# A change to a kernel

A Trainium2 kernel in raw Bass. Each change is traced through the code before it is run; then its result is given, and at the end why.

## The inputs

The reference program's inputs, by name, type and shape:

~~~text
L0_attn_x: float32 [16, 512, 128]
L0_attn_W_attn: float32 [384, 128]
L0_attn_W_proj: float32 [128, 128]
L0_ffn_router_w: float32 [128, 8]
L0_ffn_router_b: float32 [8]
L0_ffn_w1: float32 [8, 128, 512]
L0_ffn_b1: float32 [8, 512]
L0_ffn_w2: float32 [8, 512, 128]
L0_ffn_b2: float32 [8, 128]
L1_attn_in_proj_w: float32 [128, 256]
L1_attn_in_proj_b: float32 [256]
L1_attn_conv_w: float32 [128, 1, 3]
L1_attn_conv_b: float32 [128]
L1_attn_logit_a: float32 [128]
L1_attn_ssm_b: float32 [128]
L1_attn_ssm_c: float32 [128]
L1_attn_ssm_d: float32 [128]
L1_attn_out_proj_w: float32 [128, 128]
L1_attn_out_proj_b: float32 [128]
L1_attn_ln_w: float32 [128]
L1_attn_ln_b: float32 [128]
L1_ffn_gate_w: float32 [8, 128]
L1_ffn_rms_w: float32 [128]
L1_ffn_W1: float32 [8, 352, 128]
L1_ffn_W2: float32 [8, 352, 128]
L1_ffn_W3: float32 [8, 128, 352]
~~~

## The kernel

This version passes the check below. Parts that the changes do not touch are left out, as marked.

~~~python
from contextlib import ExitStack
import numpy as np
import concourse.bass as bass
from concourse import mybir
F32 = mybir.dt.float32
BF16 = mybir.dt.bfloat16
F16 = mybir.dt.float16
I32 = mybir.dt.int32
U16 = mybir.dt.uint16
ALU = mybir.AluOpType
ACT = mybir.ActivationFunctionType
AX = mybir.AxisListType.X
P = 128
C = 128
T = 512
NB = 16
TT = T // P
EPS = 1e-5
RMS_EPS = 1e-6
H = 16
D = C // H
G = 4
# ... lines 23 to 28 stand in the diff
E = 8
KTOP = 256
DE = 352
FC = [128, 128, 96]
YP = C + E
def rec_rows(of, parts=8):
# ... lines 35 to 41 stand in the diff
        def sem(name):
            return ctx.enter_context(nc.semaphore(name))
        qop = [sb(f"qop{i}", [P, H, T], BF16) for i in range(2)]
        kop = [sb(f"kop{i}", [P, H, T], BF16) for i in range(2)]
        vaug = [sb(f"vaug{i}", [P, TT, H, 32], F32) for i in range(2)]
        probs = [[sb(f"probs{i}_{j}", [P, HG, W[j]], F32) for j in range(TT)] for i in range(2)]
# ... lines 48 to 54 stand in the diff
        mv = sb("mv", [P, TT, 2], F32)
        veps = sb("veps", [P, TT], F32)
        rstd = sb("rstd", [P, TT], F32)
        mhalf = sb("mhalf", [P, TT], F32)
        zeros = sb("zeros", [P, T], F32)
        warm = sb("warm", [P, 1], F32)
        xn = sb("xn", [P, TT, C], F32)
        xT = sb("xT", [P, T], F32)
        parts = [sb(f"parts{n}", [P, 3, T], BF16) for n in range(2)]
        rest = sb("rest", [P, T], F32)
        mx = sb("mx", [P, TT, HG], F32)
        mhl = sb("mhl", [P, TT, 2, HG], BF16)
        mT = sb("mT", [2 * HG, T], BF16)
# ... lines 68 to 72 left out
        s_first = sem("x_first")
        s_rest = sem("x_rest")
        s_init = [sem(f"init{i}") for i in range(2)]
        s_vzero = sem("vzero")
        s_vinit = sem("vinit")
        s_rows = [sem(f"rows{i}") for i in range(2)]
        s_stat = sem("stat")
        s_rstd = sem("rstd_ready")
        s_xn = sem("xn_ready")
        s_mr = sem("misc_ready")
        s_mf = sem("misc_free")
        s_hi = sem("hi_ready")
        s_mid = sem("mid_ready")
        s_lo = sem("lo_ready")
        s_pw = sem("parts_written")
        s_op = sem("operands")
        s_sr = sem("scores_ready")
        s_su = sem("scores_used")
        s_hl = sem("max_parts")
# ... lines 92 to 97 stand in the diff
        EN = 6
        s_units = []
        for j in range(TT):
            n = [4, 2, 1, 1][j]
            s_units += [(j, h, n) for h in range(0, HG, n)]
        e_units = [(0, 0, 2), (0, 2, 2), (1, 0, 2), (1, 2, 2), (2, 0, 4), (3, 0, 4)]
        ORDER = ["S0", "S1", "E0", "M", "V2", "V3", "E1", "S2", "S3", "E2", "S4", "E3", "S5", "S6", "E4", "S7",
                 "E5", "S8", "V0", "V1", "S9", "S10"]
        REST = 16 * (nb // 2 - 1)
        MISC0 = 4
        MISC = 2 * G
        def use_max(b, st, last):
            if isinstance(b, int) and b == nb:
                return MISC0 - 1 + MISC * (nb - 1) + G
            return MISC0 - 1 + MISC * b + (st if last else (0, 3, 5, 7)[st])
        def use_next(b, k):
            return MISC0 - 1 + MISC * b + (1, 2, 4, 6)[k]
        def there(u):
            return not isinstance(u, int) or 0 <= u < G * nb
        def steps(eng, step, tail):
            def body(n, b, last):
                for st in range(G):
                    step(n, b, st, last)
            for b in range(2):
                body(b, b, False)
            with eng.Fori(1, nb // 2 - 1) as i:
                for n in range(2):
                    body(n, 2 * i + n, False)
            for b in (nb - 2, nb - 1):
                body(b % 2, b, b == nb - 1)
            for st in range(tail):
                step(0, nb, st, True)
        block = ctx.enter_context(nc.Block())
# ... lines 131 to 137 stand in the diff
                sp.wait_ge(s_init[n], 2)
# ... lines 139 to 144 stand in the diff
                u = G * b + st - 1
                if there(u):
                    m, g = (n, st - 1) if st else (1 - n, G - 1)
                    sp.wait_ge(s_mf, use_max(b, st, last) + 1)
                    for a in range(2):
                        sp.dma_start(qop[m][ROW_MAX + a:ROW_MAX + a + 1, HG * g:HG * g + HG, :], mT[HG * a:HG * a + HG])\
                            .then_inc(s_mrow, 16)
                if isinstance(b, int) and b == nb and st == 2:
                    sp.wait_ge(s_inv, 1)
                    sp.dma_start(rec_rows(rec_scr[0:nb - LATE]), sums[0][:]).then_inc(s_rw, 16)
                u = G * b + st - 3
                if there(u):
                    bb, g = (b, st - 3) if st == 3 else (b - 1, st + 1)
                    sp.wait_ge(s_yc, u + 2)
                    sp.dma_start(y_scr[bass.ds(bb, 1), HG * g:HG * g + HG].rearrange("b h r q -> (b h r) q"), ysb[g % 2][:])\
                        .then_inc(s_yw[g % 2], 16)
                if isinstance(b, int) and b == nb - 1 and st == 0:
                    for half in s_yw:
                        sp.wait_ge(half, 16 * 2 * (nb - LATE))
                    sp.dma_start(sums[0][:].rearrange("p (k q) -> p k q", k=2),
                                 kept_sums(y_scr, 0, nb - LATE).rearrange("b (p k) q -> (b p) k q", k=2)).then_inc(s_sum, 16)
# ... lines 166 to 168 left out
        def _(pool):
            pool.memset(mhalf[:], -0.5).then_inc(s_vinit, 1)
            pool.memset(zeros[:], 0.0).then_inc(s_vinit, 1)
            pool.wait_ge(s_vinit, 2)
            def clear_v(n):
                pool.memset(vaug[n][:], 0.0).then_inc(s_vzero, 1)
                pool.wait_ge(s_vzero, n + 1)
                pool.memset(vaug[n][:, :, :, D:2 * D], 1.0).then_inc(s_vinit, 1)
            def keep_part(n, b, s):
                if s == 0 and b >= 2:
                    pool.wait_ge(s_op, 16 * 6 * (b - 1))
                pool.wait_ge(s_lo, 2 * b + s + 1)
                pool.dma_start(qkv_scr[n, s].rearrange("a p q -> p a q"), parts[s][:]).then_inc(s_pw, 16)
            def place(n, b):
                pool.wait_ge(s_pw, 32 * b + 32)
                if b >= 2:
                    pool.wait_ge(s_er, EN * G * (b - 1))
                row = 0
                for k in (3, 2, 1):
                    w = 8 * k
                    q_src = qkv_scr[n, 0, 0:k].rearrange("a (d h) q -> (a d) (h q)", d=D)
                    pool.dma_start(qop[n][row:row + w].rearrange("p h q -> p (h q)"), q_src).then_inc(s_op, 16)
                    k_src = qkv_scr[n, 1, 3 - k].rearrange("(d h) q -> d (h q)", d=D)
# ... lines 192 to 219 stand in the diff
                    pe.wait_ge(s_mf, use)
                for t in range(TT):
                    mm = pe.transpose(psM[:, P * t:P * t + P], xn[:, t], ident[:])
                mm.then_inc(s_mr, 1)
            def project(which, use):
                pe.wait_ge(s_mf, use)
                if which < 2:
                    pe.matmul(psM[:], wT[:, which], xT[:], start=True, stop=True).then_inc(s_mr, 1)
                else:
                    for t in range(TT):
                        mm = pe.matmul(psM[:, P * t:P * t + P], xT[:, P * t:P * t + P], wT[:, 2], start=True, stop=True)
                    mm.then_inc(s_mr, 1)
            x_transposes(0, None)
            for s in range(3):
                if s == 0:
                    pe.wait_ge(s_yc, 1)
                project(s, s + 1)
            def step(n, b, st, last):
                    g = st
                    u_exp = G * b + st - 2
                    m, e = (n, st - 2) if st >= 2 else (1 - n, st + 2)
# ... lines 241 to 247 stand in the diff
                        k = int(what[1:]) if len(what) > 1 else 0
                        if what[0] == "S" and there(G * b):
                            j, h0, nh = s_units[k]
                            w = P * (j + 1)
                            u = UN * g + k
                            bank = psS[u % 2]
                            pe.wait_ge(s_su, UN * G * b + u)
                            out = bank[:, 0:nh * w].rearrange("p (h k) -> p h k", h=nh)
                            pe.matmul(out[:, :, P * j:w], identb[:], maskq[:, 0:nh, :], start=True, stop=False, skip_group_check=True)
                            for h in range(nh):
                                hh = HG * g + h0 + h
                                mm = pe.matmul(out[:, h, :], qop[n][0:96, hh, P * j:P * j + P], kop[n][0:96, hh, 0:w],
                                               start=False, stop=(h == nh - 1), skip_group_check=True)
                            mm.then_inc(s_sr, 1)
                        if what[0] == "E" and there(u_exp):
                            j, h0, nh = e_units[k]
                            u = k
                            bank = psE[u % 2]
                            if k == 0:
                                pe.wait_ge(s_mrow, 32 * (u_exp + 1))
                            per = nh // 2 if j < 3 else 4
# ... lines 269 to 283 stand in the diff
                                mm = pe.matmul(psY[32 * h:32 * h + 32, P * k:T], vaug[m_v][:, k, HG * e_v + h, :], probs[e_v % 2][k][:, h, :],
                                               start=(k == 0), stop=(k == TT - 1), skip_group_check=True)
                            if k == TT - 1:
                                mm.then_inc(s_pv, 1)
                        if what == "S4" and st == 1 and not last:
                            project(1, use_next(b, 2))
                        if what[0] == "M" and there(G * b + st - 1):
                            pe.wait_ge(s_hl, 2 * (G * b + st))
                            pe.wait_ge(s_mf, use_max(b, st, last))
                            for t in range(TT):
                                mm = pe.transpose(psMb[0:2 * HG, P * t:P * t + P],
                                                  mhl[:, t].rearrange("p a h -> p (a h)"), identb[:])
# ... lines 296 to 300 left out
        def _(dve):
            def norm_stats(b):
                for t in range(TT):
                    bn = dve.bn_stats(stats[:, t], x_all[:, bass.ds(TT * b + t, 1), :].rearrange("p a c -> p (a c)"))
# ... lines 305 to 307 left out
                for t in range(TT):
                    bn = dve.bn_aggr(mv[:, t], stats[:, t])
                bn.then_inc(s_stat, 1)
                dve.wait_ge(s_stat, 3 * b + 2)
                dve.tensor_scalar(veps[:], mv[:, :, 1], EPS, None, ALU.add).then_inc(s_stat, 1)
            def norm_apply(b, used):
                dve.wait_ge(s_rstd, b + 1)
                dve.wait_ge(s_mr, used)
                for t in range(TT):
                    i = dve.tensor_scalar(xn[:, t], x_all[:, bass.ds(TT * b + t, 1), :].rearrange("p a c -> p (a c)"),
                                          mv[:, t, 0:1], rstd[:, t:t + 1], ALU.subtract, ALU.mult)
# ... lines 319 to 325 stand in the diff
            dve.tensor_scalar(wT[:, 0], wT[:, 0], D ** -0.5, None, ALU.mult).then_inc(s_yc, 1)
            def split(b, s):
                dve.wait_ge(s_hi, 2 * b + s + 1)
                dve.wait_ge(s_lo, 2 * b + s)
                dve.tensor_tensor(rest[:], psM[:], parts[s][:, 0], ALU.subtract).then_inc(s_mf, 1)
            for s in range(2):
                split(0, s)
            dve.memset(qop[1][:].bitcast(F32), 0.0).then_inc(s_init[1], 1)
            dve.memset(kop[1][:].bitcast(F32), 0.0).then_inc(s_init[1], 1)
            def step(n, b, st, last):
                g = st
                real = there(G * b)
# ... lines 338 to 341 left out
                if real and there(G * b + g - 1):
                    dve.wait_ge(s_hl, 2 * (G * b + g))
                for k in range(UN):
                    if k == 2:
                        if there(G * b + st - 1):
                            dve.wait_ge(s_mr, use_max(b, st, last) + 1)
                            if there(G * b + st - 2):
                                dve.wait_ge(s_mrow, 32 * (G * b + st - 1))
                            dve.tensor_copy(mT[:], psMb[0:2 * HG, 0:T]).then_inc(s_mf, 1)
                        if st == 0 and not last:
                            norm_apply(b + 1, use_max(b, st, last))
                    if real:
# ... lines 354 to 356 left out
                        dve.wait_ge(s_sr, UN * G * b + u + 1)
# ... lines 358 to 361 left out
                if real:
                    dve.wait_ge(s_su, 1 + UN * G * b + UN * (g + 1))
                    if there(G * b + st - 1):
                        dve.wait_ge(s_mr, use_max(b, st, last) + 1)
                    dve.tensor_copy(mhl[:, :, 0], mx[:]).then_inc(s_hl, 1)
                    dve.wait_ge(s_hl, 2 * (G * b + g) + 1)
                    dve.tensor_tensor(mhl[:, :, 1], mx[:], mhl[:, :, 0], ALU.subtract).then_inc(s_hl, 1)
# ... lines 369 to 374 left out
        def _(act):
            def copy_x(use):
                act.wait_ge(s_mr, use + 1)
                act.activation(xT[:], psM[:], ACT.Copy).then_inc(s_mf, 1)
            def hi_part(b, s, use):
                act.wait_ge(s_mr, use + 1)
                act.wait_ge(s_pw, 32 * b)
                act.activation(parts[s][:, 0], psM[:], ACT.Copy).then_inc(s_hi, 1)
            def copy_v(n, use):
                act.wait_ge(s_mr, use + 1)
                act.activation(vaug[n][:, :, :, 0:D], psM[:].rearrange("p (t h d) -> p t h d", t=TT, h=H), ACT.Copy)\
                   .then_inc(s_mf, 1)
# ... lines 387 to 391 left out
            act.activation(warm[:], ident[:, 0:1], ACT.Exp).then_inc(s_ex, 1)
# ... lines 393 to 397 left out
            def step(n, b, st, last):
                u = G * b + st - 2
                if there(u):
                    if there(u - 2):
                        act.wait_ge(s_pv, u - 1)
                    for k in range(EN):
                        j, h0, nh = e_units[k]
                        act.wait_ge(s_er, EN * u + k + 1)
                        bank, pr = psE[k % 2], probs[st % 2][j]
                        if j < 2:
                            src, dst = bank[:, :, 0:W[j]], pr[:, h0:h0 + 2, :]
                        elif j == 2:
                            src, dst = bank[:], pr[:].rearrange("p (a h) q -> p a (h q)", a=2)
                        else:
                            src, dst = bank[:, 0], pr[:].rearrange("p h q -> p (h q)")
                        act.activation(dst, src, ACT.Exp).then_inc(s_ex, 1)
# ... lines 414 to 419 left out
                if not last:
                    if st == 0 and not there(u):
                        copy_x(use_next(b, 0))
                    if st == 0 and isinstance(b, int) and b == 0:
                        for k in range(1, nb // 2):
                            act.dma_start(x_all[:, 2 * TT * k:2 * TT * k + 2 * TT, :], x_in[:, 2 * TT * k:2 * TT * k + 2 * TT, :])\
# ... lines 426 to 435 left out
            copy_y(G * nb - 1, 1)
# ... lines 437 to 444 left out
class Norm:
    OPS = 8
    def __init__(self, sb, tiles=TT, means=1):
# ... lines 448 to 455 left out
    def run(self, dve, groups, s, u, n=0, between=None, eps=EPS):
        base = self.OPS * u
# ... lines 458 to 468 left out
        dve.wait_ge(s, base + 1)
        dve.tensor_tensor(a, me, mo, ALU.subtract).then_inc(s, 1)
# ... lines 471 to 473 left out
        dve.wait_ge(s, base + 4)
# ... lines 475 to 477 left out
        dve.wait_ge(s, base + 6)
        dve.tensor_tensor(var, b, c, ALU.add).then_inc(s, 1)
        fill(3)
        dve.wait_ge(s, base + 7)
# ... lines 482 to 490 left out
def project(nc, x_all, y_scr, rec_scr, shared, w_projT, xbuf, rw, rb, tab, sctab, sc, ident, nb):
    nt = nb * TT
    with ExitStack() as ctx:
        sb = lambda name, shape, dt: ctx.enter_context(nc.sbuf_tensor("pj_" + name, shape, dt))
        sem = lambda name: ctx.enter_context(nc.semaphore("pj_" + name))
        two = lambda name, shape: [sb(f"{name}{i}", shape, F32) for i in range(2)]
        ysb, sums, s_yw, s_sum, s_inv, s_rw, s_sc = shared
# ... lines 498 to 511 left out
        s_w, s_y, s_pr, s_x1, s_chain, s_rs, s_x1st, s_set, s_xn, s_tr, s_xT, s_lr, s_lg, s_c, s_ex = (
# ... lines 513 to 521 left out
        def _(sp):
            def load(n, b):
                one = bass.ds(b, 1)
                sp.dma_start(num[n][:], y_scr[one, :, 0:D, :].rearrange("b h r q -> (b r) h q")).then_inc(s_ld[n], 16)
                src = rec_scr[one].rearrange("b h q -> b (h q)")
                sp.dma_start(rec[n][:], src.rearrange("b (h q) -> b h q", h=H).to_broadcast([D, H, T])).then_inc(s_ld[n], 16)
# ... lines 528 to 531 left out
            sp.dma_start(sums[1][:], kept_sums(y_scr, nb - LATE, nb).rearrange("b h (c q) -> (b h) c q", c=P // LATE // H))\
                .then_inc(s_sum, 16)
            def step(n, s):
                if isinstance(s, int) and s == 3:
                    sp.wait_ge(s_inv, 2)
                    sp.dma_start(rec_rows(rec_scr[nb - LATE:nb], P // LATE), sums[1][:]).then_inc(s_rw, 16)
# ... lines 538 to 562 left out
        def _(pe):
            pe.wait_ge(s_w, 16 * 3)
            def step(n, s):
# ... lines 566 to 580 left out
                if some(s - 2):
                    pe.wait_ge(s_xn, s - 1)
                    for t in range(TT):
                        i = pe.transpose(psX[n][:, P * t:P * t + P], xn[n][:, t], ident[:])
# ... lines 585 to 587 left out
        def _(dve):
            dve.wait_ge(s_w, 16 * 3)
            def step(n, s):
                m = 1 - n
                if some(s):
                    dve.wait_ge(s_pr, s + 1)
                    xb = x_all[:, bass.ds(TT * s, TT), :].rearrange("p t c -> p (t c)")
                    dve.tensor_tensor(xb, psP[n][:], xb, ALU.add).then_inc(s_x1, 1)
                def normalise(t):
                    if some(s - 1):
                        i = dve.tensor_scalar(xn[m][:, t], x_all[:, bass.ds(TT * (s - 1) + t, 1), :].rearrange("p a c -> p (a c)"),
                                              nrm.mean[m][:, t:t + 1], rstd[:, t:t + 1], ALU.subtract, ALU.mult)
# ... lines 600 to 607 left out
                if some(s):
                    nrm.run(dve, [(0, TT, lambda t: x_all[:, bass.ds(TT * s + t, 1), :].rearrange("p a c -> p (a c)"), lambda: (s_x1, s + 1))],
# ... lines 610 to 623 left out
            dve.tensor_tensor(lg[:], lg[:], top[:].unsqueeze(2).to_broadcast([P, nt, E]), ALU.subtract).then_inc(s_c, 1)
            dve.wait_ge(s_ex, 1)
# ... lines 626 to 629 left out
            dve.tensor_tensor(sc[:], ex[:], tot[:].unsqueeze(2).to_broadcast([P, nt, E]), ALU.mult).then_inc(s_c, 1)
        @block.scalar
        def _(act):
            for dst, src in ((wp[:], w_projT), (rws[:], rw), (rbs[:], rb.partition_broadcast(P).to_broadcast([P, TT, E]))):
                act.dma_start(dst, src).then_inc(s_w, 16)
            def step(n, s):
                if some(s):
                    act.wait_ge(s_x1, s + 1)
                    act.dma_start(xbuf[:, bass.ds(TT * s, TT), :], x_all[:, bass.ds(TT * s, TT), :]).then_inc(s_x1st, 16)
# ... lines 639 to 647 left out
            act.activation(ex[:], lg[:], ACT.Exp).then_inc(s_ex, 1)
# ... lines 649 to 651 left out
def choose(nc, sc, s_sc, ident, cst, idx, nb):
# ... lines 653 to 655 left out
    with ExitStack() as ctx:
        sb = lambda name, shape, dt: ctx.enter_context(nc.sbuf_tensor("ch_" + name, shape, dt))
        sem = lambda name: ctx.enter_context(nc.semaphore("ch_" + name))
# ... lines 659 to 667 left out
        base = [sb(f"base{i}", [P, 1], F32) for i in range(2)]
# ... lines 669 to 709 left out
        def _(sp):
            for dst, name in ((same, "c_same"), (tri, "c_tri"), (ones, "c_ones"), (strict, "c_strict"), (iota, "c_iota"), (tileno, "c_tileno"), (slotno, "c_slotno")):
                sp.dma_start(dst[:], cst[name][0:dst.shape[0], 0:dst.shape[1]]).then_inc(s_cst, 16)
            sp.dma_start(step[:], cst["c_step"]).then_inc(s_cst, 16)
            sp.wait_ge(s_sc, 16)
        @block.tensor
        def _(pe):
            for j in range(nj):
                i = pe.transpose(psA[:, P * j:P * j + P], sc[:, 16 * j:16 * j + 16, :].rearrange("p t e -> p (t e)"), ident[:])
# ... lines 719 to 725 left out
            pe.transpose(psA[:, 0:P], thrb[:], ident[:]).then_inc(s_thrT, 1)
# ... lines 727 to 756 left out
        def _(dve):
# ... lines 758 to 762 left out
            dve.memset(base[0][:], 0.0)
            dve.memset(base[1][:], 0.0)
# ... lines 765 to 774 left out
            def find(keys, found, k, rounds, given):
                for j in range(2):
                    i = dve.tensor_scalar(junk[j][:], keys[:], cand[:, j:j + 1], 0.0, ALU.is_ge, ALU.add, accum_out=cnt[:, j:j + 1])
# ... lines 778 to 782 left out
                dve.tensor_scalar(junk3[:], psR[:, 0:3], KTOP - 0.5, 0.0, ALU.is_ge, ALU.add, accum_out=digit[:]).then_inc(s_cp, 1)
                dve.wait_ge(s_cp, 3 * rounds + 3)
                unit = step[:, bass.ds(k, 1), 0]
                dve.scalar_tensor_tensor(out=cand[:], in0=unit.to_broadcast([P, 4]), scalar=digit[:, 0:1], in1=ahead[:],
# ... lines 787 to 790 left out
            with dve.Fori(1, DIGITS) as k:
                find(high, base[0], k, k - 1, k)
            dve.wait_ge(s_cp, 3 * (DIGITS - 1) + 1)
            dve.tensor_scalar(above[:], high[:], base[0][:, 0:1], 65535.0, ALU.is_gt, ALU.mult)
            link(dve.scalar_tensor_tensor(out=lowf[:], in0=high[:], scalar=base[0][:, 0:1], in1=low[:], op0=ALU.is_equal, op1=ALU.mult))
# ... lines 796 to 798 left out
            with dve.Fori(0, DIGITS) as k:
                find(key, base[1], k, k + DIGITS - 1, k + DIGITS + 1)
            dve.wait_ge(s_cp, 3 * (2 * DIGITS - 1) + 1)
            dve.tensor_copy(bits[:, 0:1], base[1][:])
            link(dve.tensor_copy(bits[:, 1:2], base[0][:]))
            dve.tensor_copy(thrb[:], bits[:].bitcast(F32).to_broadcast([P, P])).then_inc(s_marks, 1)
            dve.wait_ge(s_thrT, 1)
            link(dve.tensor_copy(thr[:], psA[:, 0:E]))
            tb = thr[:].unsqueeze(1).to_broadcast([P, nt, E])
# ... lines 808 to 816 left out
            link(dve.tensor_tensor(incl[:], incl[:], tots[:], ALU.subtract))
            link(dve.tensor_tensor(pe_[:], psB[:, 0:nn].rearrange("p (t e) -> p t e", e=E), incl[:].rearrange("p e t -> p t e"), ALU.add))
            link(dve.tensor_tensor(pe_[:], pe_[:], cgt[:].unsqueeze(1).to_broadcast([P, nt, E]), ALU.add))
# ... lines 820 to 829 left out
            for e in range(E):
                i = dve.tensor_scalar(ge[:, e], iota[:], pex[:, e:e + 1], None, ALU.is_ge)
# ... lines 832 to 839 left out
            link(dve.tensor_tensor(rr[:], slotno[:], pr[:, :, 0], ALU.subtract))
# ... lines 841 to 845 left out
def expert_choice(nc, idx, tab, sctab, w1, b1, w2, b2, xbuf, ident, nb):
    nt = nb * TT
    FT = 4
    with ExitStack() as ctx:
        sb = lambda name, shape, dt: ctx.enter_context(nc.sbuf_tensor("ec_" + name, shape, dt))
        sem = lambda name: ctx.enter_context(nc.semaphore("ec_" + name))
# ... lines 852 to 908 left out
        def _(pe):
            def body(n, e, last):
                pe.wait_ge(s_xg[e % 3], 32 * (e // 3 + 1))
                pe.wait_ge(s_xT, e)
                for h in range(2):
                    i = pe.transpose(psX[n][:, P * h:P * h + P], xg[:, bass.ds(2 * e + h, 1), :].rearrange("p a c -> p (a c)"), ident[:])
# ... lines 915 to 970 left out
def mixer(nc, x_all, xbuf, ident, win, wout, prm, rows, loads, nb):
    with ExitStack() as ctx:
        sb = lambda name, shape, dt: ctx.enter_context(nc.sbuf_tensor("mx_" + name, shape, dt))
        sem = lambda name: ctx.enter_context(nc.semaphore("mx_" + name))
# ... lines 975 to 1005 left out
        def _(sp):
            sp.dma_start(prm_s[:], prm).then_inc(s_prm, 16)
            def load(n, b):
                sp.dma_start(x_all[:, bass.ds(TT * b, TT), :], xbuf[:, bass.ds(TT * b, TT), :]).then_inc(s_ld[n], 16)
            for n in range(2):
                load(n, n)
            for dst, src in ((win_s[:], win), (wout_s[:], wout)):
                sp.dma_start(dst, src).then_inc(s_w, 16)
# ... lines 1014 to 1017 left out
            for dst, src in loads:
                sp.dma_start(dst, src).then_inc(s_ahead, 16)
            sp.wait_ge(s_ahead, 16 * len(loads))
        @block.gpsimd
        def _(pool):
# ... lines 1023 to 1027 left out
            def factors(s, lo, hi):
                pool.wait_ge(s_n, Norm.OPS * s + 16)
                cols = slice(lo, hi)
                pool.tensor_tensor(rstd[:, cols], nrm.veps[:, cols], mhalf[:, cols], ALU.pow).then_inc(s_r, 1)
            factors(-1, 0, TT)
            def step(s, n):
                b = s - 2
                if live(s + 1, nb) or live(b, nb):
# ... lines 1036 to 1041 left out
                    factors(s, 0 if live(s + 1, nb) else TT, 2 * TT if live(b, nb) else TT)
                if live(b, nb):
                    pool.tensor_tensor(t2[:], x_all[:, bass.ds(TT * b, TT), :], rows_s[:, 2], ALU.add)
# ... lines 1045 to 1049 left out
                if live(b, nb):
# ... lines 1051 to 1054 left out
                    pool.tensor_tensor(x_all[:, bass.ds(TT * b, TT), :], t1[:], t2[:], ALU.add).then_inc(s_x3, 1)
            skewed(pool, nb, step)
        @block.tensor
        def _(pe):
            pe.wait_ge(s_w, 16 * (TT + 2))
            def step(s, n):
# ... lines 1061 to 1068 left out
                if live(s, nb):
# ... lines 1070 to 1072 left out
                    for t in range(TT):
                        i = pe.transpose(psX[:, P * t:P * t + P], xn[n][:, t], ident[:])
# ... lines 1075 to 1116 left out
        def _(dve):
# ... lines 1118 to 1123 left out
            dve.tensor_copy(decayb[:], decay[:].to_broadcast([P, T])).then_inc(s_pre, 1)
            dve.wait_ge(s_pre, 4)
            def x_tile(s, t):
                return x_all[:, bass.ds(TT * s + t, 1), :].rearrange("p a c -> p (a c)")
# ... lines 1128 to 1130 left out
            def step(s, n):
                m = 1 - n
                if live(s, nb):
# ... lines 1134 to 1137 left out
                    for t in range(TT):
                        i = dve.tensor_scalar(xn[n][:, t], x_tile(s, t), nrm.mean[0][:, t:t + 1], rstd[:, t:t + 1], ALU.subtract, ALU.mult)
# ... lines 1140 to 1179 left out
                if live(s - 2, nb):
# ... lines 1181 to 1184 left out
                    for t in range(TT):
                        u = TT + t
                        i = dve.tensor_scalar(hn[n][:, t], ho[n][:, t], nrm.mean[0][:, u:u + 1], rstd[:, u:u + 1], ALU.subtract, ALU.mult)
# ... lines 1188 to 1198 left out
def ahead_loads(nc, ctx, nb, gwT, rmsw, W1T, W2T, W3T, cst):
# ... lines 1200 to 1204 left out
    loads = [(a["gate_w"][:], gwT), (a["rms_w"][:], rmsw), (a["iotae"][:], cst["c_iotae"][:, 0:nt]), (a["w1s"][:], W1T),
             (a["w2s"][:], W2T), (a["tri"][:], cst["c_tri"]), (a["ones"][:], cst["c_ones"]),
             (a["strict"][:], cst["c_strict"][0:nt, 0:nt]), (a["iota"][:], cst["c_iota"]),
             (a["tileno"][:], cst["c_tileno"][0:nt]), (a["jcol"][:], cst["c_slotno"])]
    loads += [(a["w3s"][0:w, f], W3T[P * f:P * f + w]) for f, w in enumerate(FC)]
    return a, loads
def gate(nc, x_all, ident, ahead, mask, rows, zeros, ytab, s_out, out, nb):
    nt = nb * TT
    with ExitStack() as ctx:
        sb = lambda name, shape, dt: ctx.enter_context(nc.sbuf_tensor("gt_" + name, shape, dt))
        sem = lambda name: ctx.enter_context(nc.semaphore("gt_" + name))
# ... lines 1216 to 1231 left out
        s_set, s_c, s_p, s_y, s_tr, s_yT, s_lr, s_lg, s_kept, s_ex, s_wf, s_mul, s_acc, s_scaled = (sem(n) for n in (
            "set", "chain", "powers", "y_ready", "turned", "yT_ready", "logits_ready", "logits_kept",
            "rows_kept", "exp_ready", "weights_full", "multiplied", "factors", "matrices_scaled"))
        s_base = [sem(f"base{n}") for n in range(2)]
        block = ctx.enter_context(nc.Block())
        @block.sync
        def _(sp):
            sp.wait_ge(s_set, 3)
            for r in (nt * P, nt * P + P):
                sp.dma_start(ytab[r:r + P], zeros[:]).then_inc(s_out, 16)
                sp.dma_start(out[r:r + P], zeros[:, 0:C]).then_inc(s_out, 16)
            outp = out[0:nt * P].rearrange("(p t) c -> p t c", p=P)
            q = nt // 4
            for n, by in ((0, 0), (2, 1), (1, 0), (3, 1)):
                sp.wait_ge(s_base[by], nb // 4 * (n % 2 + 1))
                sp.dma_start(outp[:, q * n:q * n + q], x_all[:, q * n:q * n + q]).then_inc(s_out, 16)
# ... lines 1248 to 1250 left out
        def _(pool):
            pool.memset(mhalf[:], -0.5).then_inc(s_set, 1)
            pool.memset(zeros[:], 0.0).then_inc(s_set, 1)
# ... lines 1254 to 1265 left out
            for b in range(nb // 2):
                one_seq = slice(TT * b, TT * b + TT)
                wide = lambda a: a[:, one_seq].unsqueeze(2).to_broadcast([P, TT, C])
                if b:
                    pool.wait_ge(s_base[0], b)
                pool.tensor_tensor(scaled[:], x_all[:, one_seq, :], wide(acc_a), ALU.mult).then_inc(s_mul, 1)
                pool.wait_ge(s_mul, b + 1)
                pool.tensor_tensor(x_all[:, one_seq, :], scaled[:], wide(acc_b), ALU.add).then_inc(s_base[0], 1)
        @block.vector
        def _(dve):
# ... lines 1276 to 1280 left out
            for k in range(2):
                h = nt // 2
                part = slice(h * k, h * (k + 1))
                for t in range(h * k, h * (k + 1)):
                    i = dve.bn_stats(stats[:, t], x_all[:, t])
                link(i)
                me, m2e, mo, m2o = (stats[:, part, j] for j in (1, 2, 4, 5))
                link(dve.tensor_tensor(a_[:, part], me, mo, ALU.subtract))
# ... lines 1289 to 1298 left out
            def make(n, b):
# ... lines 1300 to 1302 left out
                for t in range(TT):
                    k = TT * b + t
                    i = dve.tensor_scalar(y[n][:, t], x_all[:, bass.ds(k, 1), :].rearrange("p a c -> p (a c)"),
                                          mean[:, bass.ds(k, 1)], ry[:, bass.ds(k, 1)], ALU.subtract, ALU.mult)
# ... lines 1307 to 1328 left out
            for k in range(2):
                link(dve.tensor_reduce(top[k][:], lg[:], AX, ALU.max))
                link(dve.tensor_tensor(pen[:], lg[:], top[k][:].unsqueeze(2).to_broadcast([P, nt, E]), ALU.is_equal))
                link(dve.scalar_tensor_tensor(out=pen[:], in0=pen[:], scalar=-100.0, in1=iotae[:], op0=ALU.mult, op1=ALU.add))
                link(dve.tensor_reduce(low[:], pen[:], AX, ALU.min))
                link(dve.tensor_tensor(oh[k][:], pen[:], low[:].unsqueeze(2).to_broadcast([P, nt, E]), ALU.is_equal))
                if k == 0:
                    link(dve.scalar_tensor_tensor(out=lg[:], in0=oh[0][:], scalar=-1e30, in1=lg[:], op0=ALU.mult, op1=ALU.add))
            link(dve.tensor_tensor(d[:], top[1][:], top[0][:], ALU.subtract))
            dve.wait_ge(s_ex, 1)
# ... lines 1339 to 1341 left out
            bc = lambda a: a[:].unsqueeze(2).to_broadcast([P, nt, E])
# ... lines 1343 to 1347 left out
        def _(pe):
            pe.wait_ge(s_scaled, 1)
            def turn(n, b):
                for t in range(TT):
                    k = pe.transpose(psX[n][:, P * t:P * t + P], y[n][:, t], ident[:])
# ... lines 1353 to 1368 left out
        def _(act):
# ... lines 1370 to 1380 left out
            def raise_x(b):
                for t in range(TT):
                    k = TT * b + t
                    x = x_all[:, bass.ds(k, 1), :].rearrange("p a c -> p (a c)")
# ... lines 1385 to 1390 left out
            act.activation(ex[:], d[:], ACT.Exp).then_inc(s_ex, 1)
            with act.Fori(nb - 2, nb) as b:
                raise_x(b)
def dispatch(nc, mask, ahead, s_out, ghl, first, past, slot, emap, nb):
    nt = nb * TT
    ntl = 2 * nt + 2 * E
    with ExitStack() as ctx:
        sb = lambda name, shape, dt=F32: ctx.enter_context(nc.sbuf_tensor("di_" + name, shape, dt))
        sem = lambda name: ctx.enter_context(nc.semaphore("di_" + name))
# ... lines 1400 to 1425 left out
        def _(dve):
# ... lines 1427 to 1431 left out
            def sum_e(dst, src):
                return dve.tensor_reduce(dst, src, AX, ALU.add)
# ... lines 1434 to 1440 left out
            link(dve.tensor_tensor(full[:], iota[:, 0:nt].unsqueeze(1).to_broadcast([P, E, nt]),
                                   cnt[:].unsqueeze(2).to_broadcast([P, E, nt]), ALU.is_lt))
# ... lines 1443 to 1445 left out
            dve.tensor_tensor(start[:], last[:], tiles[:], ALU.subtract)
            tno = iota[:, 0:ntl].unsqueeze(2).to_broadcast([P, ntl, E])
            row = lambda a, n=P: a[0:n].unsqueeze(1).to_broadcast([n, ntl, E])
# ... lines 1449 to 1452 left out
            link(dve.tensor_tensor(cmp[:], row(iota[:, 0:E]), ef[:].unsqueeze(2).to_broadcast([P, ntl, E]), ALU.is_equal))
            link(dve.tensor_tensor(prod[:], cmp[:], row(start), ALU.mult))
            link(sum_e(rel[:], prod[:]))
            link(dve.tensor_tensor(rel[:], iota[:, 0:ntl], rel[:], ALU.subtract))
# ... lines 1457 to 1460 left out
            for dst, src in ((first, pex), (past, pinc)):
                link(dve.tensor_tensor(prod[0:nt], cmp[0:nt], row(src, nt), ALU.mult))
                link(sum_e(dst[:], prod[0:nt]))
                link(dve.tensor_tensor(dst[:], dst[:], o[0:nt], ALU.subtract))
# ... lines 1465 to 1467 left out
        def _(pool):
            counts = pex[:].unsqueeze(2).to_broadcast([nt, E, P])
# ... lines 1470 to 1473 left out
            pool.tensor_tensor(ghl[:, 1, :, 0:P], rank[:], ghl[:, 0, :, 0:P], ALU.subtract).then_inc(s_rank, 1)
def experts(nc, ident, ahead, ghl, first, past, slot, emap, ytab, out, nb):
    nt = nb * TT
    ntl = 2 * nt + 2 * E
    with ExitStack() as ctx:
        sb = lambda name, shape, dt=F32: ctx.enter_context(nc.sbuf_tensor("ex_" + name, shape, dt))
        sem = lambda name: ctx.enter_context(nc.semaphore("ex_" + name))
        w1s, w2s, w3s, jcol = (ahead[n] for n in ("w1s", "w2s", "w3s", "jcol"))
        iota = ahead["iota"][0:nt, 0:P]
        after = [sb(f"after{i}", [nt, P], BF16) for i in range(2)]
        oh = [sb(f"oh{i}", [nt, P], BF16) for i in range(2)]
        junk = sb("junk", [P, P], BF16)
        place = [sb(f"place{i}", [P, 1]) for i in range(2)]
# ... lines 1487 to 1500 left out
        s_aft, s_oh, s_rk, s_pl, s_id, s_x, s_xT, s_g, s_s, s_w, s_h, s_ht, s_hc, s_y, s_yc, s_g2 = (sem(n) for n in (
            "after", "onehot", "ranks", "place", "index", "turned", "xT_ready", "gate_ready", "silu",
# ... lines 1503 to 1508 left out
        def steps(eng, fn, before, after_, unroll=8):
# ... lines 1510 to 1523 left out
        def _(dve):
            def onehot(t, k):
                n = k % 2
                dve.tensor_scalar(after[n][:], iota, first[:, bass.ds(t, 1)], None, ALU.is_ge).then_inc(s_aft, 1)
# ... lines 1528 to 1530 left out
            def index(t, k):
                n = k % 2
                wait(dve, s_rk, t + 1)
                dve.tensor_scalar(junk[:], psI[:, 0:P], slot[:, bass.ds(t, 1)], 0.0, ALU.is_le, ALU.add, accum_out=place[n][:])\
                    .then_inc(s_pl, 1)
                wait(dve, s_pl, 3 * t + 1)
                dve.scalar_tensor_tensor(out=pad[n][:], in0=place[n][:], scalar=float(P), in1=jcol[:, n:n + 1], op0=ALU.is_ge, op1=ALU.mult)\
                   .then_inc(s_pl, 1)
                dve.scalar_tensor_tensor(out=rowf[n][:], in0=place[n][:], scalar=float(nt), in1=psI[:, P:P + 1], op0=ALU.mult,
# ... lines 1540 to 1582 left out
        def _(pe):
# ... lines 1584 to 1588 left out
            def turn(t, k):
                n = k % 4
                wait(pe, s_gt[n], 4 * (t - n) + 16)
                pe.transpose(psX[:, 0:P], xg[n][:, 0:C], ident[:]).then_inc(s_x, 1)
            def step(s, k):
                if has(s - 1):
                    m = (k - 1) % 2
                    wait(pe, s_h, s)
                    for f, wd in enumerate(FC):
                        i = pe.transpose(psH[0:wd, P * f:P * f + P], h[m][:, P * f:P * f + wd], ident[:])
# ... lines 1599 to 1643 left out
def two_blocks_kernel(nc, x, wattnT, wprojT, rw, rb, w1, b1, w2, b2, win, wout, prm, rows, gwT, rmsw, W1T, W2T, W3T, cst, out):
    nb = NB
# ... lines 1646 to 1648 left out
    qkv_scr = dram("qkv_scr", [2, 2, 3, P, T], BF16)
    y_scr = dram("y_scr", [nb, H, 32, T])
    rec_scr = dram("rec_scr", [nb, H, T])
# ... lines 1652 to 1655 left out
    with ExitStack() as keep:
        def sb(ctx, name, shape, dt=F32):
            return ctx.enter_context(nc.sbuf_tensor(name, shape, dt))
        x_all = sb(keep, "x_all", [P, nt, C])
        ident = sb(keep, "ident", [P, P])
        with ExitStack() as ctx:
            scores = sb(ctx, "sc", [P, nt, E])
            idx = sb(ctx, "idx", [P, 2 * E], I32)
            shared = ([sb(ctx, f"ysb{i}", [P, T]) for i in range(2)],
                      [sb(ctx, "sums0", [(nb - LATE) * 8, H * T // 8]), sb(ctx, "sums1", [P, LATE * H * T // P])],
                      [ctx.enter_context(nc.semaphore(f"y_written{i}")) for i in range(2)],
                      ctx.enter_context(nc.semaphore("sums_loaded")),
                      ctx.enter_context(nc.semaphore("sums_inverted")),
# ... lines 1669 to 1675 stand in the diff
        with ExitStack() as ctx:
            ahead, loads = ahead_loads(nc, ctx, nb, gwT, rmsw, W1T, W2T, W3T, cst)
            mixer(nc, x_all, x_scr, ident, win, wout, prm, rows, loads, nb)
            mask = sb(ctx, "mask", [P, nt, E], BF16)
            ghl = sb(ctx, "ghl", [nt, 2, E, P + 1], BF16)
            first = sb(ctx, "first", [nt, 2 * nt + 2 * E])
            past = sb(ctx, "past", [nt, 2 * nt + 2 * E])
            slot = sb(ctx, "slot", [P, 2 * nt + 2 * E])
            emap = sb(ctx, "emap", [P, 2 * nt + 2 * E], I32)
            with nc.semaphore("experts_ready") as s_out:
                rows_sb = sb(ctx, "table_rows", [P, nt, YP])
                zeros = sb(ctx, "table_zeros", [P, YP])
                gate(nc, x_all, ident, ahead, mask, rows_sb, zeros, expert_tab, s_out, out, nb)
                dispatch(nc, mask, ahead, s_out, ghl, first, past, slot, emap, nb)
            experts(nc, ident, ahead, ghl, first, past, slot, emap, expert_tab, out, nb)
def constants(nt, bf16):
    i = np.arange(P)
    wide = lambda a, shape, dt: np.ascontiguousarray(np.broadcast_to(a, shape)).astype(dt)
    below = np.where(i[None, :] > i[:, None], np.float32(-1e30), np.float32(0))
    start = 2.0 ** (-2.0 ** (-(np.log2(H) - 3)))
    slopes = np.array([start * start ** k for k in range(H)], dtype=np.float32).astype(np.float64)
    rows, rest = [], slopes[:, None] * (np.arange(T) - T / 2)
    for _ in range(3):
        part = rest.astype(np.float32).astype(bf16)
# ... lines 1700 to 1709 stand in the diff
        c_strict=(i[:, None] < i[None, :]).astype(bf16),
        c_step=wide(digits, (P, 9, 5), np.float32),
        c_iota=wide(np.arange(float(KTOP)), (P, KTOP), np.float32), c_tileno=wide(i[:, None], (P, E), bf16),
        c_slotno=wide(i[:, None] + 128.0 * (np.arange(2 * E) % 2)[None], (P, 2 * E), np.float32),
        c_iotae=wide(np.arange(float(E)), (P, nt, E), np.float32))
def layout(a):
    nt = NB * TT
    order = np.arange(C).reshape(H, D).T.reshape(-1)
    c = {k: np.asarray(v) for k, v in a.items()}
    w_attn = c["L0_attn_W_attn"]
    return dict(
        x=c["L0_attn_x"].reshape(nt, P, C).transpose(1, 0, 2), wattnT=np.concatenate([w_attn[0:C][order], w_attn[C:2 * C][order], w_attn[2 * C:]]).T,
# ... lines 1722 to 1725 left out
        prm=np.stack([c["L1_attn_in_proj_b"][:C], c["L1_attn_in_proj_b"][C:], *c["L1_attn_conv_w"][:, 0].T,
                      c["L1_attn_conv_b"], c["L1_attn_logit_a"], c["L1_attn_ssm_b"], c["L1_attn_ssm_c"],
                      c["L1_attn_ssm_d"]], 1),
        rows=np.stack([c["L1_attn_out_proj_b"], c["L1_attn_ln_w"], c["L1_attn_ln_b"]]),
        gwT=c["L1_ffn_gate_w"].T, rmsw=c["L1_ffn_rms_w"].reshape(P, 1), W1T=c["L1_ffn_W1"].transpose(2, 0, 1),
        W2T=c["L1_ffn_W2"].transpose(2, 0, 1), W3T=c["L1_ffn_W3"].transpose(2, 0, 1))
def kernel(**inputs):
    import concourse.bacc as _bacc
    from concourse.bass_utils import run_bass_kernel_spmd as _run
    nt = NB * TT
    nc = _bacc.Bacc("TRN2", target_bir_lowering=False, num_devices=1)
    host = {**layout(inputs), **constants(nt, mybir.dt.np(BF16))}
    arrays, args, cst = {}, {}, {}
    for name, a in host.items():
        a = np.ascontiguousarray(a)
        arrays[name] = a
        ap = nc.dram_tensor(name, a.shape, mybir.dt.from_np(a.dtype), kind="ExternalInput").ap()
        if name[0:2] == "c_":
            cst[name] = ap
# ... lines 1745 to 1747 left out
    two_blocks_kernel(nc, cst=cst, out=out, **args)
    r = _run(nc, [arrays], core_ids=[0])
    return r.results[0]["out"][0:nt * P].reshape(P, nt, C).transpose(1, 0, 2).reshape(NB, T, C)
~~~

## The check

Each version is built for the chip and then run in the instruction-level simulator with its race detector on. The run must end, and the outputs must be finite and agree with the reference within bounds. A version can fail by a data race, a semaphore race, a deadlock, NaN or inf, wrong values, a read of memory that it has not written, or a refusal by the build. The simulator fills memory that was never written with NaN and refuses most reads of bytes that still belong to an earlier tile.

## Change 1, to the kernel above

~~~diff
--- before.py
+++ after.py
@@ -23,6 +23,9 @@
 HG = H // G
 TERMS = [(0, 0), (1, 0), (2, 0), (0, 1), (1, 1), (0, 2)]
 ROW_ALIBI = 8 * len(TERMS)
+ROW_SUB = ROW_ALIBI + 3
+SUB = 16
+NSUB = T // SUB - 1
 ROW_MAX = 96
 LATE = 2
 W = [T - P * j for j in range(TT)]
@@ -35,7 +38,7 @@
     return of.rearrange("b h q -> b (h q)").rearrange("b (p q) -> (b p) q", p=parts)
 def kept_sums(y_scr, lo, hi):
     return y_scr[lo:hi, :, D, :]
-def attention(nc, x_all, ident, x_in, w_attnT, qkv_scr, y_scr, rec_scr, shared, c_ident, c_identb, c_maskq, c_maskk, c_rows, nb=NB):
+def attention(nc, x_all, ident, x_in, w_attnT, qkv_scr, y_scr, rec_scr, shared, c_ident, c_identb, c_maskq, c_rows, c_subs, nb=NB):
     with ExitStack() as ctx:
         def sb(name, shape, dt):
             return ctx.enter_context(nc.sbuf_tensor(name, shape, dt))
@@ -48,7 +51,6 @@
         ysb, sums, s_yw, s_sum, s_inv, s_rw, _ = shared
         identb = sb("identb", [P, P], BF16)
         maskq = sb("maskq", [P, HG, P], BF16)
-        maskk = sb("maskk", [P, HG, P], BF16)
         wT = sb("wT", [P, 3, C], F32)
         stats = sb("stats", [P, TT, 6], F32)
         sync6 = sb("sync6", [P, 6], F32)
@@ -92,6 +94,7 @@
         s_mrow = sem("max_rows")
         s_er = sem("exp_in_ready")
         s_ex = sem("exp_done")
+        s_msk = sem("future_cleared")
         s_pv = sem("pv_done")
         s_yc = sem("y_copied")
         UN = 11
@@ -131,7 +134,7 @@
         @block.sync
         def _(sp):
             for dst, src in ((x_all[:, 0:2 * TT, :], x_in[:, 0:2 * TT, :]), (ident[:], c_ident), (identb[:], c_identb),
-                             (maskq[:], c_maskq), (maskk[:], c_maskk),
+                             (maskq[:], c_maskq),
                              (wT[:], w_attnT.rearrange("c (s f) -> c s f", s=3))):
                 sp.dma_start(dst, src).then_inc(s_first, 16)
             def constant_rows(n):
@@ -139,6 +142,9 @@
                 for dst, a, b in ((kop[n][ROW_ALIBI:ROW_ALIBI + 3], 0, 3), (qop[n][ROW_ALIBI:ROW_ALIBI + 3], 3, 6),
                                   (kop[n][ROW_MAX:ROW_MAX + 2], 6, 8)):
                     sp.dma_start(dst.rearrange("p h q -> p (h q)"), c_rows[a:b]).then_inc(s_rows[n], 16)
+                for dst, a in ((kop[n], 0), (qop[n], NSUB)):
+                    sp.dma_start(dst[ROW_SUB:ROW_SUB + NSUB], c_subs[a:a + NSUB].unsqueeze(1).to_broadcast([NSUB, H, T]))\
+                        .then_inc(s_rows[n], 16)
             for n in range(2):
                 constant_rows(n)
             def step(n, b, st, last):
@@ -192,28 +198,48 @@
                     pool.dma_start(kop[n][row:row + w].rearrange("p h q -> p (h q)"), k_src.unsqueeze(0).to_broadcast([k, D, H * T]))\
                         .then_inc(s_op, 16)
                     row += w
-            def prepare(n, b, first=False):
+            def factors(b):
                 pool.wait_ge(s_xn, b)
                 pool.wait_ge(s_stat, 3 * b + 3)
                 pool.tensor_tensor(rstd[:], veps[:], mhalf[:], ALU.pow).then_inc(s_rstd, 1)
-                if first:
-                    clear_v(0)
-                for s in range(2):
-                    pool.wait_ge(s_mf, s + 2 if first else MISC0 + MISC * (b - 1) + 2 * s + 2)
-                    pool.tensor_tensor(parts[s][:, 1], rest[:], zeros[:], ALU.add).then_inc(s_mid, 1)
-                    pool.wait_ge(s_mid, 2 * b + s + 1)
-                    pool.tensor_tensor(parts[s][:, 2], rest[:], parts[s][:, 1], ALU.subtract).then_inc(s_lo, 1)
-                    keep_part(n, b, s)
-                if b == 1:
-                    pool.wait_ge(s_init[1], 2)
-                place(n, b)
-            prepare(0, 0, True)
+            def split_rest(b, s):
+                pool.wait_ge(s_mf, MISC0 + MISC * (b - 1) + 2 * s + 2 if b else s + 2)
+                pool.tensor_tensor(parts[s][:, 1], rest[:], zeros[:], ALU.add).then_inc(s_mid, 1)
+                pool.wait_ge(s_mid, 2 * b + s + 1)
+                pool.tensor_tensor(parts[s][:, 2], rest[:], parts[s][:, 1], ALU.subtract).then_inc(s_lo, 1)
+                keep_part(b % 2, b, s)
+            def clear_future(u, j):
+                if 0 <= u < G * nb:
+                    pool.wait_ge(s_ex, 1 + EN * u + (2, 4, 5, 6)[j])
+                    block_ = probs[u % 2][j][:, :, 0:P]
+                    pool.affine_select(block_, block_, [[0, HG], [1, P]], ALU.is_ge, 0.0, base=0, channel_multiplier=-1).then_inc(s_msk, 1)
+            factors(0)
+            clear_v(0)
+            for s in range(2):
+                split_rest(0, s)
+            place(0, 0)
             clear_v(1)
-            for b in range(1, nb):
-                prepare(b % 2, b)
+            for b in range(nb + 1):
+                more = b + 1 < nb
+                for st in range(G if b < nb else 2):
+                    u = G * b + st - 2
+                    if st == 0 and more:
+                        factors(b + 1)
+                    if st == 1 and more:
+                        split_rest(b + 1, 0)
+                    if st == 2 and more:
+                        if b == 0:
+                            pool.wait_ge(s_init[1], 2)
+                        place(1 - b % 2, b + 1)
+                    for j in range(2):
+                        clear_future(u, j)
+                    if st == 1 and more:
+                        split_rest(b + 1, 1)
+                    for j in range(2, TT):
+                        clear_future(u, j)
         @block.tensor
         def _(pe):
-            pe.wait_ge(s_first, 96)
+            pe.wait_ge(s_first, 80)
             def x_transposes(b, use):
                 pe.wait_ge(s_xn, b + 1)
                 if not (use is None):
@@ -241,7 +267,7 @@
                     m_old, e_old = (n, st - 3) if st >= 3 else (1 - n, st + 1)
                     if st == 0 and there(G * b):
                         pe.wait_ge(s_op, 16 * 6 * (b + 1))
-                        pe.wait_ge(s_rows[n], 48)
+                        pe.wait_ge(s_rows[n], 80)
                     for what in ORDER:
                         if what == "S6" and st == 0 and not last:
                             x_transposes(b + 1, use_next(b, 0))
@@ -269,15 +295,14 @@
                             pe.wait_ge(s_ex, EN * u_exp + u)
                             for h in range(0, nh, per):
                                 out = bank[:, h // per, 0:per * W[j]].rearrange("p (h q) -> p h q", h=per)
-                                pe.matmul(out[:, :, 0:P], identb[:], maskk[:, 0:per, :], start=True, stop=False, skip_group_check=True)
                                 for a in range(per):
                                     hh = HG * e + h0 + h + a
                                     mm = pe.matmul(out[:, a, :], kop[m][:, hh, P * j:P * j + P], qop[m][:, hh, P * j:T],
-                                                   start=False, stop=(a == per - 1), skip_group_check=True)
+                                                   start=(a == 0), stop=(a == per - 1), skip_group_check=True)
                             mm.then_inc(s_er, 1)
                         u_v, m_v, e_v = (u_exp, m, e) if k < 2 else (u_exp - 1, m_old, e_old)
                         if what[0] == "V" and there(u_v):
-                            pe.wait_ge(s_ex, 1 + EN * u_v + [2, 4, 5, 6][k])
+                            pe.wait_ge(s_msk, TT * u_v + k + 1)
                             if k == 0:
                                 pe.wait_ge(s_yc, u_v + 1)
                             for h in range(HG):
@@ -319,7 +344,7 @@
                 i.then_inc(s_xn, 1)
             dve.memset(qop[0][:].bitcast(F32), 0.0).then_inc(s_init[0], 1)
             dve.memset(kop[0][:].bitcast(F32), 0.0).then_inc(s_init[0], 1)
-            dve.wait_ge(s_first, 96)
+            dve.wait_ge(s_first, 80)
             norm_stats(0)
             norm_apply(0, 0)
             dve.memset(sync6[:], 0.0).then_inc(s_su, 1)
@@ -1669,7 +1694,7 @@
                       ctx.enter_context(nc.semaphore("rec_written")),
                       ctx.enter_context(nc.semaphore("scores_stored")))
             attention(nc, x_all, ident, x, wattnT, qkv_scr, y_scr, rec_scr, shared, cst["c_ident"], cst["c_identb"],
-                      cst["c_maskq"], cst["c_maskk"], cst["c_rows"], nb)
+                      cst["c_maskq"], cst["c_rows"], cst["c_subs"], nb)
             project(nc, x_all, y_scr, rec_scr, shared, wprojT, x_scr, rw, rb, norm_tab, score_tab, scores, ident, nb)
             choose(nc, scores, shared[-1], ident, cst, idx, nb)
             expert_choice(nc, idx, norm_tab, score_tab, w1, b1, w2, b2, x_scr, ident, nb)
@@ -1700,10 +1725,13 @@
         rows.append(part)
         rest = rest - part.astype(np.float64)
     rows += [np.ones((H, T), bf16)] * 3 + [-np.ones((H, T), bf16)] * 2
+    sub_of, sub = np.arange(T) // SUB, 1 + np.arange(NSUB)[:, None]
+    subs = np.concatenate([sub_of == sub, np.where(sub_of < sub, -1e30, 0.0)])
     digits = np.array([[4.0 ** (7 - k) * j for j in (1, 1, 2, 3)] + [4.0 ** (7 - k) * 3 - 0.5] for k in range(9)])
     return dict(
         c_ident=np.eye(P, dtype=np.float32), c_identb=np.eye(P, dtype=np.float32).astype(bf16),
-        c_maskq=wide(below[:, None], (P, HG, P), bf16), c_maskk=wide(below.T[:, None], (P, HG, P), bf16),
+        c_maskq=wide(below[:, None], (P, HG, P), bf16),
+        c_subs=subs.astype(bf16),
         c_rows=np.stack(rows).reshape(8, H * T),
         c_same=(i[:, None] % E == i[None, :] % E).astype(np.float16),
         c_tri=(i[:, None] <= i[None, :]).astype(bf16), c_ones=np.ones((P, P), bf16),
~~~

### Trace

**Step 1. Hunks in order.**
- Constants: ROW_SUB = 51, SUB = 16, NSUB = 31.
- Signature: `c_maskk` goes, `c_subs` comes; buffer `maskk` is dropped.
- Semaphore `s_msk` is added.
- SP: one first load fewer; two more DMAs per `n` into `kop`/`qop` rows 51..81 on `s_rows[n]`.
- Pool: `prepare` becomes `factors`, `split_rest` and `place`, interleaved with `clear_future`, which edits `probs` and increments `s_msk`.
- PE: `s_first` 80, `s_rows` 80; the E mask matmul goes and `start=(a == 0)` comes; V waits on `s_msk`.
- DVE: `s_first` 80.
- Host: `c_subs` [62, 512] in bf16, `c_maskk` removed.

**Step 2. First loads.** Five DMAs remain (x_all, ident, identb, maskq, wT): 5·16 = 80. PE and DVE both wait for 80. The ACT prologue around `warm` is partly left out, so whether it names `s_first` is not visible.

**Step 3. Sub-block rows.** Rows 51..81 lie above the ALiBi rows 48..50 and below ROW_MAX = 96. `place` writes rows 0..47: 24 + 16 + 8 = 48. So nothing overwrites them later. Source `c_subs[a:a+31].unsqueeze(1).to_broadcast([31, H, T])` matches destination [31, 16, 512], bf16 to bf16. With outer dim 31, one engine takes about 496 short runs, far below 65,535. The DMA follows `sp.wait_ge(s_init[n], 2)`, after both memsets. Increments per n: 3 + 2 = 5, giving 80, and PE waits for the full 80 before the batch's first S.

**Step 4. Mask values.** The kop row for sub s is 1 where key//16 == s, s = 1..31. The qop row is -1e30 where query//16 < s. The product masks each key in a later sub-block and adds zero elsewhere, 0·(-1e30) included. S uses rows 0:96, so it sees them as well as `maskq`; the sum -2e30 is finite, and the maximum over keys ≤ query stays exact. E uses all 128 rows. Future keys inside one sub-block stay unmasked before Exp. Could that overflow? The largest slope is 2^-0.5, so ALiBi adds at most 15·0.707 = 10.6 above the query's position, plus a score difference; fp32 exp needs about 88. The select then writes 0 there. Input scale is not printed, but this margin is wide.

**Step 5. PSUM bits in E.** Units j<2 have per = 1, so each head sits alone in a bank with start=True. For j=2, per = 2 with 2·256 = 512 columns; for j=3, 4·128 = 512. The Trainium skill's PSUM page says that first_mm clears the bits of the whole bank on the written quadrants, and that a later matmul without it overwrites where the bit is clear. Heads a>0 use disjoint columns with clear bits, so they overwrite. Every column of every head is written.

**Step 6. The select.** The value is q - p with `is_ge`, on `probs[..][j][:, :, 0:P]`, keys on partitions and queries from P·j. It keeps q ≥ p and fills 0 for the future. The pattern counts [HG, P] = [4, 128] equal the view's. Operands are SBUF fp32 on Pool, with no PSUM. Blocks j are separate tensors, so neighbouring selects share no bytes.

**Step 7. Counts.** ACT leaves `s_ex` = 1 + 6u + k + 1 after unit k. Pool waits 1+6u+(2,4,5,6)[j]: j=0 needs units 0,1; j=1 units 2,3; j=2 unit 4; j=3 unit 5. Then `s_msk` = 4u+j+1, the value V k waits for. u=0: V0 waits 1; u=63: V3 waits 256. Pool reaches u=63 at b=16, st=1, and u=62 at st=0. Parity: Pool uses u%2, ACT st%2 with u = 4b+st-2, PE e_v%2; all equal.

**Step 8. Lost edge?** V no longer waits on `s_ex`. `copy_v` on ACT precedes that batch's exps, Pool waits for those exps, and PE waits for Pool, so the edge is carried. For reuse, ACT writes probs of u after `act.wait_ge(s_pv, u - 1)`, meaning V3 of u-2 is complete, and each V of u-2 followed its select. Both ACT against Pool and ACT against PE are ordered.

**Step 9. Pool order, deadlock?** Middle trip b=2. At st=0, `factors(3)` waits `s_xn` 3 and `s_stat` 12, needed before `norm_apply(3)` at DVE's k==2; Pool's prior clears (u=5) need E5 of the previous step, which precedes it. At st=1, u=7: `split_rest(3,0)` waits `s_mf` 22 (use_next 21, plus 1), then clears j=0,1, then `split_rest(3,1)` waits 24. The k projection is at S4 of PE st=1. V2, V3 in that step concern u=6, cleared at Pool st=0. V0, V1 of u=7 need only j=0,1, placed before the second split. V2, V3 of u=7 come in PE st=2; does the split depend on them? M at st=2 waits `s_mf` 24 and stands before V2 in ORDER, so that split must already precede V2. No cycle.

**Step 10. `place(1, 3)` at st=2.** It waits `s_pw` 128 and `s_er` 6·4·2 = 48, E of u ≤ 7, issued in PE st=1, whose V0 and V1 are cleared. It then clears u=8, whose V0 comes later in st=2. PE needs `s_op` 384 only at b=3. First trip b=0: u = -2, -1 are skipped and `s_init[1]` is awaited before `place(1, 1)`.

**Step 11. Reuse in the split chain.** Pool writes parts for b+1 after `place(b)` waited `s_pw` 32b+32. `qkv_scr` reuse is guarded by `s_op` 96(b-1). `rest` is guarded by DVE's `s_lo` wait, `rstd` by `s_xn`. `split_rest(0, s)` waits s+2, as in the old prologue, and `clear_v(1)` still follows `place(0, 0)`.

**Step 12. Weighing.** The riskiest new access is Pool's in-place write to `probs`, between ACT and PE. It is closed by `pool.wait_ge(s_ex, ...)`, `pe.wait_ge(s_msk, TT * u_v + k + 1)` and the `s_pv` wait. Residual doubt lies in the hidden ACT prologue and in positions of splits within hidden DVE/ACT steps. Printed lines show no fault, so a pass is the forecast.

Verdict before the run: it passes the check (chance of passing: 84 in 100).

### Result

The version passed the check. It also gave the right result on a Trainium2 chip.

## Why change 1 passed

A near version produced NaN or inf:

~~~text
NonfiniteError: dt.float32@psE0_set:[[1024, 128], [1, 1024]]_acted has 5 nonfinite elements, 0.003814697265625%
~~~

From that version to this one:

~~~diff
--- before.py
+++ after.py
@@ -24,4 +24,7 @@
 TERMS = [(0, 0), (1, 0), (2, 0), (0, 1), (1, 1), (0, 2)]
 ROW_ALIBI = 8 * len(TERMS)
+ROW_SUB = ROW_ALIBI + 3
+SUB = 16
+NSUB = T // SUB - 1
 ROW_MAX = 96
 LATE = 2
@@ -36,5 +39,5 @@
 def kept_sums(y_scr, lo, hi):
     return y_scr[lo:hi, :, D, :]
-def attention(nc, x_all, ident, x_in, w_attnT, qkv_scr, y_scr, rec_scr, shared, c_ident, c_identb, c_maskq, c_rows, nb=NB):
+def attention(nc, x_all, ident, x_in, w_attnT, qkv_scr, y_scr, rec_scr, shared, c_ident, c_identb, c_maskq, c_rows, c_subs, nb=NB):
     with ExitStack() as ctx:
         def sb(name, shape, dt):
@@ -140,4 +143,7 @@
                                   (kop[n][ROW_MAX:ROW_MAX + 2], 6, 8)):
                     sp.dma_start(dst.rearrange("p h q -> p (h q)"), c_rows[a:b]).then_inc(s_rows[n], 16)
+                for dst, a in ((kop[n], 0), (qop[n], NSUB)):
+                    sp.dma_start(dst[ROW_SUB:ROW_SUB + NSUB], c_subs[a:a + NSUB].unsqueeze(1).to_broadcast([NSUB, H, T]))\
+                        .then_inc(s_rows[n], 16)
             for n in range(2):
                 constant_rows(n)
@@ -262,5 +268,5 @@
                     if st == 0 and there(G * b):
                         pe.wait_ge(s_op, 16 * 6 * (b + 1))
-                        pe.wait_ge(s_rows[n], 48)
+                        pe.wait_ge(s_rows[n], 80)
                     for what in ORDER:
                         if what == "S6" and st == 0 and not last:
@@ -1689,5 +1695,5 @@
                       ctx.enter_context(nc.semaphore("scores_stored")))
             attention(nc, x_all, ident, x, wattnT, qkv_scr, y_scr, rec_scr, shared, cst["c_ident"], cst["c_identb"],
-                      cst["c_maskq"], cst["c_rows"], nb)
+                      cst["c_maskq"], cst["c_rows"], cst["c_subs"], nb)
             project(nc, x_all, y_scr, rec_scr, shared, wprojT, x_scr, rw, rb, norm_tab, score_tab, scores, ident, nb)
             choose(nc, scores, shared[-1], ident, cst, idx, nb)
@@ -1720,8 +1726,11 @@
         rest = rest - part.astype(np.float64)
     rows += [np.ones((H, T), bf16)] * 3 + [-np.ones((H, T), bf16)] * 2
+    sub_of, sub = np.arange(T) // SUB, 1 + np.arange(NSUB)[:, None]
+    subs = np.concatenate([sub_of == sub, np.where(sub_of < sub, -1e30, 0.0)])
     digits = np.array([[4.0 ** (7 - k) * j for j in (1, 1, 2, 3)] + [4.0 ** (7 - k) * 3 - 0.5] for k in range(9)])
     return dict(
         c_ident=np.eye(P, dtype=np.float32), c_identb=np.eye(P, dtype=np.float32).astype(bf16),
         c_maskq=wide(below[:, None], (P, HG, P), bf16),
+        c_subs=subs.astype(bf16),
         c_rows=np.stack(rows).reshape(8, H * T),
         c_same=(i[:, None] % E == i[None, :] % E).astype(np.float16),
~~~

The easiest place to break was Exp on ACT. It runs on the scores of a whole diagonal block before Pool's `affine_select` writes zeros over the future keys.

From the code, the largest slope is 2^-0.5 = 0.707. A key up to 127 places past the query in a 128-wide block gets up to 127 · 0.707 = 89.8 above the ALiBi term at the query, and fp32 exp overflows near 88.7. The select comes after Exp and cannot prevent that inf.

What prevents it is the `c_subs` rows: `sub_of == sub` in `kop` and `np.where(sub_of < sub, -1e30, 0.0)` in `qop`. Only future keys of the same 16-wide sub-block stay unmasked, at most 15 · 0.707 = 10.6. `pe.wait_ge(s_rows[n], 80)` holds PE until all five row loads have landed.

The near version lacks exactly these rows. Its message names `psE0` with `_acted` and 5 nonfinite elements of 128 · 1024 = 131,072. Likely these are the longest future distances in the steepest head; the message gives no positions.

The deciding rule, fp32 exp range plus a check on every Exp result, comes from the code's numbers and the message. That the select would have replaced the inf on a chip is not run.

The trace in hindsight. The forecast was right. Step 4 decided it: it asked whether the unmasked keys could overflow and closed it with 15 · 0.707 = 10.6 against 88. It did not work out the 89.8 that arises without the rows.

Step 9 is loose at "that split must already precede V2": `s_mf` 24 is raised by DVE's `split(3, 1)`, and Pool's second split follows that count. The absence of a cycle still holds: that count needs PE's k projection at S4 and its S5 and S6 of st=1, ACT's `hi_part`, DVE's reductions up to k == 6 and Pool's first split, none of which waits for Pool's second split, and the clears of j=2 and j=3 that follow need E4 and E5 of the same PE step, which do not wait for them.

The other recounted values hold: 80, 22, 24, 48, 128, 256, 384.

Step 2 (ACT prologue) and step 8 (place of `copy_v`) rested on left-out lines; step 4 guessed the input scale. The simulator pass settles these for the simulator, and the chip's right result shows no harm there.

To carry over. To carry over: when a mask is moved from before Exp to after it, compute the largest unmasked exponent from the slopes and the widest distance still unmasked, plus the score difference, and compare it with the fp32 limit near 88.7; zeroing the result later does not stop an inf on the way.
